# A change to a kernel

A Trainium2 kernel in Tile for eight cores. Each change is traced through the code before it is run; then its result is given, and at the end why.

## The inputs

From the reference program:

~~~python
kernel_name = 'mk_conv_attn_hybrid_d2_conv_nchw512_r2_1d8b85'
~~~

The reference program's inputs, by name, type and shape, before any split over the cores:

~~~text
x: bfloat16 [8, 256, 32, 32]
L0_conv_gn_w: bfloat16 [256]
L0_conv_gn_b: bfloat16 [256]
L0_conv_w_qkv: bfloat16 [768, 256]
L0_conv_b_qkv: bfloat16 [768]
L0_conv_w_proj: bfloat16 [256, 256]
L0_conv_b_proj: bfloat16 [256]
L1_attn_Wqk: bfloat16 [256, 512]
L1_attn_bqk: bfloat16 [512]
L1_attn_lepe_w: bfloat16 [256, 1, 3]
L1_attn_lepe_b: bfloat16 [256]
L1_ffn_fc1_w: bfloat16 [1024, 256]
L1_ffn_fc1_b: bfloat16 [1024]
L1_ffn_fc2_w: bfloat16 [128, 1024]
L1_ffn_fc2_b: bfloat16 [128]
~~~

## The kernel

This version passes the check below.

~~~python
import contextlib
import math
import numpy as np
import ml_dtypes
from concourse import bass, mybir
from concourse.libnrt import (
    TRN2_NUM_CORES_PER_NODE,
    PhysicalAddress,
    get_dma_mask_from_physical,
    logical_to_physical_core_id,
)
BF = mybir.dt.bfloat16
F32 = mybir.dt.float32
ACT = mybir.ActivationFunctionType
ALU = mybir.AluOpType
AX = mybir.AxisListType
def input_shard_spec():
    return {"x": (("core_a", "core_b", "hbm"), None, None, None)}
def _consts():
    p = np.arange(128)
    parts = {}
    parts["ident"] = np.eye(128)
    parts["gn"] = (p[:, None] // 8 == p[None, :] // 8) / 8.0
    c = np.eye(256) - 1.0 / 256
    parts["cen"] = np.concatenate([c[:128], c[128:]], axis=1)
    n, m = 128, 256
    pos = np.linspace(0.0, 1.0, m, dtype=np.float32) * np.float32(n - 1)
    i0 = np.clip(np.floor(pos).astype(np.int32), 0, n - 2)
    w = pos - i0
    g = np.zeros((m, n))
    ch = np.arange(m)
    for cp in range(m):
        g[cp, i0[cp]] += 0.5 * (1 - w[cp])
        g[cp, i0[cp] + 1] += 0.5 * w[cp]
    parts["g"] = np.concatenate([g[:128], g[128:]], axis=1)
    ll = 1.0 * (ch[:, None] // 2 == p[None, :])
    parts["ll"] = np.concatenate([ll[:128], ll[128:]], axis=1)
    parts["e"] = 0.5 * (ch[None, :] // 2 == p[:, None])
    parts["pair"] = -0.25 * (p[:, None] // 2 == p[None, :] // 2)
    parts["mask"] = 1.0 * (p[:, None] // 32 == p[None, :] // 32)
    parts["e4"] = 1.0 * ((p[:, None] == p[None, :] // 32))
    rot = np.zeros((128, 128))
    for d in range(128):
        if d % 32 < 16:
            rot[d, d + 16] = -1.0
        else:
            rot[d, d - 16] = 1.0
    parts["rot"] = rot
    parts["rott"] = rot.T
    inv = 1.0 / 10000.0 ** (np.arange(0, 32, 2) / 32.0)
    t = np.arange(1024)
    ang = t[:, None] * inv[None, :]
    parts["cosc"] = np.cos(ang).T[p % 16]
    parts["sinc"] = np.sin(ang).T[p % 16]
    parts["cost"] = np.cos(ang).reshape(8, 128, 16).transpose(1, 0, 2).reshape(128, 128)
    parts["sint"] = np.sin(ang).reshape(8, 128, 16).transpose(1, 0, 2).reshape(128, 128)
    parts = {k: parts[k] for k in ["ident", "gn", "mask", "e4"] + [k for k in parts if k not in ("ident", "gn", "mask", "e4")]}
    off = 0
    cols = {}
    for k, v in parts.items():
        cols[k] = (off, v.shape[1])
        off += v.shape[1]
    arr = np.concatenate([v.astype(np.float32) for v in parts.values()], axis=1)
    return np.ascontiguousarray(arr.astype(ml_dtypes.bfloat16)), cols
def kernel(tc, ins, outs):
    nc = tc.nc
    out = outs[0]
    arr, cols = _consts()
    cdram = nc.inline_tensor(arr, name="hyb_consts")
    scale = 1.0 / math.sqrt(32.0)
    with (
        tc.sbuf_pool(name="const", bufs=1) as cp,
        tc.sbuf_pool(name="big", bufs=1) as bp,
        tc.sbuf_pool(name="work", bufs=2) as wp,
    ):
        stages = contextlib.ExitStack()
        def banks(name, **bufs):
            stages.close()
            pp = stages.enter_context(tc.psum_pool(name=name, bufs=1))
            return lambda nm, tag="b": pp.tile([128, 512], F32, name=nm, tag=tag, bufs=bufs[tag])
        ps = banks("ps0", b=7, w=1)
        res = bp.tile([128, 2, 2, 512], BF, name="res")
        obuf = bp.tile([128, 2, 8, 2, 512], BF, name="obuf")
        EN = mybir.EngineType
        xs = bp.tile([128, 2, 1024], BF, name="xs", tag="sh_xs")
        xin = ins["x"][0].rearrange("(m p) h w -> p m (h w)", p=128)
        cst = cp.tile([128, arr.shape[1]], BF, name="cst")
        wq = bp.tile([128, 6, 256], BF, name="wq")
        st = cp.tile([16, 128], BF, name="st")
        two = lambda k: ins[k].rearrange("(a b) -> a b", b=128)
        bqkv = ins["L0_conv_b_qkv"].rearrange("(g h w) -> g h w", g=2, w=96)
        st3 = st[:].rearrange("r (h w) -> r h w", w=32)
        early = cols["cen"][0]
        nc.sync.dma_start(out=xs[:, 0, :], in_=xin[:, 0, :])
        nc.scalar.dma_start(out=xs[:, 1, :], in_=xin[:, 1, :])
        nc.sync.dma_start(out=cst[:, :early], in_=cdram[:, :early])
        nc.scalar.dma_start(out=st[0:2, :], in_=two("L0_conv_gn_w"))
        nc.sync.dma_start(out=wq[:], in_=ins["L0_conv_w_qkv"].rearrange("(b p) c -> p b c", p=128))
        nc.scalar.dma_start(out=st[2:4, :], in_=two("L0_conv_gn_b"))
        nc.scalar.preload_act_table_set("natural_log_exp_and_others")
        for g in range(2):
            nc.gpsimd.dma_start(out=st3[4 + g:5 + g], in_=bqkv[g:g + 1, :, 0:32])
            nc.gpsimd.dma_start(out=st3[6 + g:7 + g], in_=bqkv[g:g + 1, :, 32:64])
        bv = cp.tile([128, 256], BF, name="bv")
        nc.vector.memset(bv[:], 0.0)
        nc.gpsimd.dma_start(
            out=bv[0:1, :].rearrange("p (h w) -> p h w", w=32),
            in_=ins["L0_conv_b_qkv"].rearrange("(o h w) -> o h w", o=1, w=96)[:, :, 64:96],
        )
        nc.sync.dma_start(out=st[8:10, :], in_=two("L0_conv_b_proj"))
        nc.sync.dma_start(out=st[10:12, :], in_=two("L1_attn_lepe_b"))
        nc.sync.dma_start(out=st[12:13, :], in_=two("L1_ffn_fc2_b"))
        ones = cp.tile([128, 512], BF, name="ones")
        nc.vector.memset(ones[:], 1.0)
        onem = cp.tile([128, 128], BF, name="onem")
        nc.vector.memset(onem[:], 1.0 / 256)
        onek = cp.tile([128, 128], BF, name="onek")
        nc.vector.memset(onek[:], 1.0 / 1024)
        epsc = cp.tile([128, 3], F32, name="epsc")
        nc.vector.memset(epsc[:, 0:2], 1e-5)
        nc.vector.memset(epsc[:, 2:3], 1e-6)
        bk = cp.tile([128, 512], BF, name="bk")
        nc.vector.memset(bk[:], 0.0)
        def C(name, a=0, b=None):
            o, n = cols[name]
            return cst[:, o + a:o + (n if b is None else b)]
        ident = C("ident")
        mm = nc.tensor.matmul
        def evac(eng, out, in_):
            (nc.scalar.copy if eng is nc.scalar else eng.tensor_copy)(out=out, in_=in_)
        order = contextlib.ExitStack()
        order.enter_context(tc.manual_schedule(engines={EN.PE, EN.Activation, EN.DVE}))
        def warm_up(n):
            for _ in range(n):
                mm(warm, lhsT=ones[:, 0:128], rhs=ones[:], start=True, stop=True)
        warm = ps("warm", "w")[:]
        warm_up(9)
        gnf = cp.tile([128, 128], F32, name="gnf")
        nc.scalar.copy(out=gnf[:], in_=C("gn"))
        wT = bp.tile([128, 2, 3, 256], BF, name="wT")
        for k in range(2):
            for g in range(2):
                wtp = ps("wtp")
                for b in range(3):
                    mm(wtp[:, b * 128:(b + 1) * 128], lhsT=wq[:, 3 * g + b, k * 128:(k + 1) * 128], rhs=ident, start=True, stop=True)
                nc.scalar.copy(out=wT[:, k, :, g * 128:(g + 1) * 128].rearrange("p j (h w) -> p j h w", w=32), in_=wtp[:, 0:384].rearrange("p (h j w) -> p j h w", j=3, w=32))
        s6 = wp.tile([128, 2, 2, 6], F32, name="s6", bufs=1)
        mv = wp.tile([128, 2, 2], F32, name="mv", bufs=1)
        for m in range(2):
            for h in range(2):
                nc.vector.bn_stats(out=s6[:, m, h, :], in_=xs[:, m, h * 512:(h + 1) * 512])
            nc.vector.bn_aggr(out=mv[:, m, :], in_=s6[:, m, :, :].rearrange("p a b -> p (a b)"))
            nc.vector.scalar_tensor_tensor(out=mv[:, m, 1:2], in0=mv[:, m, 0:1], scalar=mv[:, m, 0:1], in1=mv[:, m, 1:2], op0=ALU.mult, op1=ALU.add)
        gp, cps = ps("gp"), ps("cps")
        mm(gp[:, 0:4], lhsT=gnf[:], rhs=mv[:].rearrange("p a b -> p (a b)"), start=True, stop=True)
        mm(cps[:, 0:13], lhsT=st[0:13, :], rhs=ident[0:13, 0:13], start=True, stop=True)
        gs = wp.tile([128, 2, 2], F32, name="gs", bufs=1)
        gv = wp.tile([128, 2], F32, name="gv", bufs=1)
        col = cp.tile([128, 24], F32, name="col")
        gA = wp.tile([128, 2], F32, name="gA", bufs=1)
        gB = wp.tile([128, 2], F32, name="gB", bufs=1)
        nc.vector.tensor_copy(out=gs[:].rearrange("p a b -> p (a b)"), in_=gp[:, 0:4])
        nc.vector.tensor_mul(out=gv[:], in0=gs[:, :, 0], in1=gs[:, :, 0])
        nc.vector.tensor_sub(out=gv[:], in0=gs[:, :, 1], in1=gv[:])
        nc.scalar.activation(out=gv[:], in_=gv[:], func=ACT.Ln, bias=epsc[:, 0:1])
        nc.scalar.activation(out=gv[:], in_=gv[:], func=ACT.Exp, scale=-0.5)
        nc.vector.tensor_copy(out=col[:, 0:13], in_=cps[:, 0:13])
        nc.vector.tensor_mul(out=gA[:], in0=gv[:], in1=col[:, 0:2])
        nc.vector.tensor_mul(out=gB[:], in0=gs[:, :, 0], in1=gA[:])
        nc.vector.tensor_sub(out=gB[:], in0=col[:, 2:4], in1=gB[:])
        xn = bp.tile([128, 2, 1024], BF, name="xn", tag="sh_xn")
        for m in range(2):
            nc.vector.tensor_scalar(out=xn[:, m, :], in0=xs[:, m, :], scalar1=gA[:, m:m + 1], scalar2=gB[:, m:m + 1], op0=ALU.mult, op1=ALU.add)
        warm_up(10)
        wpj = bp.tile([128, 2, 256], BF, name="wpj")
        wqk = bp.tile([128, 2, 512], BF, name="wqk")
        f1 = bp.tile([128, 8, 256], BF, name="f1", tag="sh_f1")
        f2 = bp.tile([128, 1024], BF, name="f2")
        lw = cp.tile([2, 384], BF, name="lw")
        st2 = cp.tile([8, 128], BF, name="st2")
        nc.sync.dma_start(out=cst[:, early:], in_=cdram[:, early:])
        nc.sync.dma_start(out=wpj[:], in_=ins["L0_conv_w_proj"].rearrange("(b p) c -> p b c", p=128))
        nc.sync.dma_start(out=f1[:], in_=ins["L1_ffn_fc1_w"].rearrange("(b p) c -> p b c", p=128))
        nc.sync.dma_start(out=f2[:], in_=ins["L1_ffn_fc2_w"][:, :])
        nc.sync.dma_start(out=lw[:], in_=ins["L1_attn_lepe_w"].rearrange("(a b) o k -> a (b o k)", a=2))
        nc.sync.dma_start(out=st2[:], in_=two("L1_ffn_fc1_b"))
        nc.sync.dma_start(out=bk[0:1, :], in_=ins["L1_attn_bqk"].rearrange("(o c) -> o c", o=1))
        nc.sync.dma_start(out=wqk[:], in_=ins["L1_attn_Wqk"].rearrange("(b p) c -> p b c", p=128))
        xb = bp.tile([128, 2, 1024], BF, name="xb")
        xbl = bp.tile([128, 2, 1024], BF, name="xbl")
        qk = bp.tile([128, 2, 2, 1024], BF, name="qk", tag="sh_qk")
        kz = [bp.tile([128, 4, 1024], BF, name="kz", tag="sh_kz%d" % g) for g in range(2)]
        for g in range(2):
            nc.gpsimd.memset(kz[g][:], 0.0)
        vt = bp.tile([128, 8, 256], BF, name="vt", tag="sh_vt")
        fac = cp.tile([128, 2], F32, name="fac")
        flag = cp.tile([4, 2], BF, name="flag")
        H = [slice(0, 512), slice(512, 1024)]
        def proj(p, j, g, h):
            for k in range(2):
                mm(p, lhsT=wT[:, k, j, g * 128:(g + 1) * 128], rhs=xn[:, k, H[h]], start=(k == 0), stop=(k == 1))
        def proj_evac(eng, p, j, g, sl):
            bias = col[:, 4 + 2 * j + g:5 + 2 * j + g]
            if eng is nc.scalar:
                nc.scalar.activation(out=qk[:, j, g, sl], in_=p, func=ACT.Identity, bias=bias)
            else:
                nc.vector.tensor_scalar(out=qk[:, j, g, sl], in0=p, scalar1=bias, scalar2=scale if j == 0 else 1.0, op0=ALU.add, op1=ALU.mult)
        def proj_v(tt, p):
            for t in range(2):
                sl = p[:, t * 256:(t + 1) * 256]
                tok = (tt * 2 + t) * 128
                for k in range(2):
                    mm(sl, lhsT=xn[:, k, tok:tok + 128], rhs=wT[:, k, 2, :], start=(k == 0), stop=False)
                mm(sl, lhsT=ones[:, 0:128], rhs=bv[:], start=False, stop=True)
        vscale = 64.0
        def proj_v_evac(tt, n, p):
            nc.scalar.activation(out=vt[:, tt * 2:tt * 2 + 2 * n, :], in_=p.rearrange("p (t c) -> p t c", c=256), func=ACT.Copy, scale=vscale)
        class Bound:
            def __init__(self, g):
                self.g = g
            def bank(self):
                return psa("nn", 0) if self.g == 0 else ps("nn")
            def squares(self):
                self.x2 = []
                for j in range(2):
                    x2 = wp.tile([128, 1024], BF, name="x2", tag="sq")
                    if self.g == 0:
                        nc.scalar.activation(out=x2[:], in_=qk[:, j, self.g, :], func=ACT.Square)
                    else:
                        nc.vector.tensor_mul(out=x2[:], in0=qk[:, j, self.g, :], in1=qk[:, j, self.g, :])
                    self.x2.append(x2)
            def norms(self):
                self.p = p = self.bank()
                for j in range(2):
                    for b in range(8):
                        mm(p[:, (j * 8 + b) * 4:(j * 8 + b) * 4 + 4], lhsT=self.x2[j][:, b * 128:(b + 1) * 128], rhs=C("mask")[:, 0:128:32], start=True, stop=True)
            def max1(self):
                self.n8 = wp.tile([128, 2, 4], BF, name="n8")
                nc.vector.tensor_reduce(out=self.n8[:], in_=self.p[:, 0:64].rearrange("p (j b h) -> p j h b", j=2, b=8), axis=AX.X, op=ALU.max)
            def turn(self):
                if self.g:
                    self.p = self.bank()
                for j in range(2):
                    mm(self.p[0:4, 64 + j * 128:64 + (j + 1) * 128], lhsT=self.n8[:, j, :], rhs=ident, start=True, stop=True)
            def max2(self):
                g = self.g
                n2 = wp.tile([4, 4], F32, name="n2")
                self.f4 = wp.tile([4, 1], BF, name="f4")
                nc.vector.tensor_reduce(out=n2[:, 0:2], in_=self.p[0:4, 64:320].rearrange("p (j t) -> p j t", j=2), axis=AX.X, op=ALU.max)
                nc.vector.tensor_scalar(out=n2[:, 2:3], in0=n2[:, 0:1], scalar1=n2[:, 1:2], scalar2=4096.0 / 6400.0, op0=ALU.mult, op1=ALU.mult)
                nc.vector.tensor_scalar(out=n2[:, 3:4], in0=n2[:, 2:3], scalar1=4096.0, scalar2=1.0, op0=ALU.max, op1=ALU.mult)
                nc.vector.reciprocal(out=n2[:, 3:4], in_=n2[:, 3:4])
                nc.vector.tensor_scalar(out=self.f4[:], in0=n2[:, 3:4], scalar1=4096.0, scalar2=1.0, op0=ALU.mult, op1=ALU.mult)
                nc.vector.tensor_scalar(out=flag[:, g:g + 1], in0=n2[:, 2:3], scalar1=4096.0, scalar2=1.0, op0=ALU.is_gt, op1=ALU.mult)
            def spread(self):
                if self.g:
                    self.p = self.bank()
                mm(self.p[:, 400:401], lhsT=C("e4")[0:4, :], rhs=self.f4[:], start=True, stop=True)
            def apply(self):
                g = self.g
                nc.vector.tensor_copy(out=fac[:, g:g + 1], in_=self.p[:, 400:401])
                for sl in (slice(0, 256), slice(256, 1024)) if g == 0 else (slice(0, 1024),):
                    for hh in (2, 3, 0, 1) if g == 0 else range(4):
                        r = slice(32 * hh, 32 * hh + 32)
                        nc.vector.tensor_scalar(out=kz[g][r, hh, sl], in0=qk[r, 1, g, sl], scalar1=fac[r, g:g + 1], scalar2=1.0, op0=ALU.mult, op1=ALU.mult)
        a_sb = bp.tile([128, 2, 1024], BF, name="a_sb")
        def a_evac(eng, g, sl, p):
            if eng is nc.scalar:
                nc.scalar.activation(out=a_sb[:, g, sl], in_=p, func=ACT.Copy, scale=1.0 / vscale)
            else:
                nc.vector.tensor_scalar(out=a_sb[:, g, sl], in0=p, scalar1=1.0 / vscale, scalar2=1.0, op0=ALU.mult, op1=ALU.mult)
        def scores(ksrc, g, js, hh):
            s = ps("sc")
            r = slice(32 * hh, 32 * hh + 32)
            for h in range(2):
                mm(s[:, H[h]], lhsT=ksrc[r, js], rhs=qk[r, 0, g, H[h]], start=True, stop=True)
            return s
        def scores_z(g, js, hh):
            s = ps("sc")
            for h in range(2):
                mm(s[:, H[h]], lhsT=kz[g][:, hh, js], rhs=qk[:, 0, g, H[h]], start=True, stop=True)
            return s
        def blk():
            e4 = wp.tile([128, 4, 1024], BF, name="e4", bufs=4)
            z4 = wp.tile([128, 4], F32, name="z4", bufs=5)
            rz = wp.tile([128, 4], F32, name="rz", bufs=5)
            return e4, z4, rz
        def expo(b, hh, s, bias=None, accum=False):
            kw = {}
            if bias is not None:
                kw["bias"] = bias
            if accum:
                kw["accum_out"] = b[1][:, hh:hh + 1]
            nc.scalar.activation(out=b[0][:, hh, :], in_=s[:], func=ACT.Exp, **kw)
        def row_max(nm, hh, s):
            nc.vector.tensor_reduce(out=nm[:, hh:hh + 1], in_=s[:], axis=AX.X, op=ALU.max, negate=True)
        def tree(b):
            h1 = wp.tile([128, 2, 512], BF, name="h1", tag="w4", bufs=2)
            h2 = wp.tile([128, 512], BF, name="h2", bufs=2)
            h3 = wp.tile([128, 3, 128], BF, name="h3", bufs=2)
            nc.gpsimd.tensor_add(out=h2[:], in0=b[0][:, 2, 0:512], in1=b[0][:, 2, 512:1024])
            nc.vector.tensor_add(out=h1[:], in0=b[0][:, 0:2, 0:512], in1=b[0][:, 0:2, 512:1024])
            nc.gpsimd.tensor_add(out=h2[:, 0:256], in0=h2[:, 0:256], in1=h2[:, 256:512])
            nc.vector.tensor_add(out=h1[:, :, 0:256], in0=h1[:, :, 0:256], in1=h1[:, :, 256:512])
            nc.gpsimd.tensor_add(out=h3[:, 2, :], in0=h2[:, 0:128], in1=h2[:, 128:256])
            nc.vector.tensor_add(out=h3[:, 0:2, :], in0=h1[:, :, 0:128], in1=h1[:, :, 128:256])
            nc.vector.tensor_reduce(out=b[1][:, 0:3], in_=h3[:], axis=AX.X, op=ALU.add)
        def norm_v(b, g, js):
            nc.vector.reciprocal(out=b[2][:], in_=b[1][:])
            vn = wp.tile([128, 4, 32], BF, name="vn", bufs=5)
            nc.vector.tensor_tensor(out=vn[:], in0=vt[:, js, g * 128:(g + 1) * 128].rearrange("p o (h w) -> p (o h) w", w=32), in1=b[2][:].unsqueeze(2).to_broadcast([128, 4, 32]), op=ALU.mult)
            return vn
        def weigh(pa, b, vn, first, last):
            for h in range(2):
                for hh in range(4):
                    mm(pa[h][32 * hh:32 * hh + 32, :], lhsT=vn[:, hh, :], rhs=b[0][:, hh, H[h]], start=first, stop=last, tile_position=(0, 32 * hh), skip_group_check=True)
        wpT = bp.tile([128, 2, 512], BF, name="wpT")
        f1t = bp.tile([128, 2, 1024], BF, name="f1t", tag="sh_f1t")
        f1e = bp.tile([128, 1024], BF, name="f1e")
        w2x = bp.tile([128, 8, 2, 128], BF, name="w2x")
        dg = cp.tile([128, 3, 2, 128], BF, name="dg")
        gb = cp.tile([128, 8], F32, name="gb")
        ob = cp.tile([128, 2], F32, name="ob")
        xbc = bp.tile([128, 2, 1024], BF, name="xbc")
        flagi = cp.tile([1, 1], mybir.dt.int32, name="flagi")
        def prep_x():
            for m in range(2):
                nc.gpsimd.tensor_scalar(out=xb[:, m, :], in0=xs[:, m, :], scalar1=col[:, 8 + m:9 + m], scalar2=1.0, op0=ALU.add, op1=ALU.mult)
            for m in range(2):
                nc.gpsimd.tensor_scalar(out=xbl[:, m, :], in0=xb[:, m, :], scalar1=col[:, 10 + m:11 + m], scalar2=1.0, op0=ALU.add, op1=ALU.mult)
        def prep_small():
            b2 = wp.tile([128, 1], BF, name="b2", bufs=1)
            nc.gpsimd.tensor_copy(out=b2[:], in_=col[:, 12:13])
            p = ps("smp")
            lw3 = lw[:].rearrange("a (b k) -> a b k", k=3)
            for j in range(3):
                mm(p[:, 2 * j:2 + 2 * j], lhsT=lw3[:, :, j], rhs=ident[0:2, 0:2], start=True, stop=True)
            mm(p[:, 8:16], lhsT=st2[:], rhs=ident[0:8, 0:8], start=True, stop=True)
            for m in range(2):
                mm(p[:, 16 + m:17 + m], lhsT=bk[0:1, m * 128:(m + 1) * 128], rhs=ones[0:1, 0:1], start=True, stop=True)
                mm(p[:, 18 + m:19 + m], lhsT=C("e", m * 128, m * 128 + 128), rhs=b2[:], start=True, stop=True)
            mm(p[0:1, 600:602], lhsT=ones[0:4, 0:1], rhs=flag[:], start=True, stop=True)
            yield
            nc.vector.tensor_copy(out=col[:, 13:19], in_=p[:, 0:6])
            nc.vector.tensor_copy(out=gb[:], in_=p[:, 8:16])
            nc.vector.tensor_scalar(out=col[:, 19:21], in0=p[:, 16:18], scalar1=-1.0, scalar2=1.0, op0=ALU.mult, op1=ALU.mult)
            nc.vector.tensor_copy(out=ob[:], in_=p[:, 18:20])
            nc.vector.tensor_scalar(out=col[:, 21:23], in0=p[:, 16:18], scalar1=1.0, scalar2=1.0, op0=ALU.add, op1=ALU.mult)
            fl = wp.tile([1, 1], F32, name="fl", bufs=1)
            nc.vector.tensor_reduce(out=fl[:], in_=p[0:1, 600:602], axis=AX.X, op=ALU.add)
            nc.vector.tensor_copy(out=flagi[:], in_=fl[:])
            for j in range(3):
                for m in range(2):
                    nc.gpsimd.tensor_scalar(out=dg[:, j, m, :], in0=ident, scalar1=col[:, 13 + 2 * j + m:14 + 2 * j + m], scalar2=1.0, op0=ALU.mult, op1=ALU.mult)
        def prep_wp(k):
            p = ps("wpp")
            for kk in range(2):
                mm(p[:, 512:768], lhsT=wpj[:, kk, k * 128:(k + 1) * 128], rhs=C("cen", kk * 256, kk * 256 + 256), start=(kk == 0), stop=(kk == 1))
            for kk in range(2):
                mm(p[:, kk * 128:(kk + 1) * 128], lhsT=wpj[:, kk, k * 128:(k + 1) * 128], rhs=ident, start=True, stop=True)
            yield
            nc.vector.tensor_copy(out=wpT[:, k, :].rearrange("p (a b) -> p a b", a=2), in_=p[:].rearrange("p (a b) -> p a b", a=2)[:, :, 0:256])
        def prep_f1t(k):
            p = ps("f1p")
            for b in range(8):
                mm(p[:, b * 128:(b + 1) * 128], lhsT=f1[:, b, k * 128:(k + 1) * 128], rhs=ident, start=True, stop=True)
            yield
            nc.vector.tensor_copy(out=f1t[:, k, :], in_=p[:])
        def prep_f1e():
            p = ps("f1ep")
            for h in range(2):
                for k in range(2):
                    mm(p[:, H[h]], lhsT=C("g", k * 128, k * 128 + 128), rhs=f1t[:, k, H[h]], start=(k == 0), stop=(k == 1))
            yield
            nc.vector.tensor_copy(out=f1e[:], in_=p[:])
        def prep_w2x(h):
            p = ps("w2p")
            for b in range(4):
                mm(p[:, b * 128:(b + 1) * 128], lhsT=f2[:, (4 * h + b) * 128:(4 * h + b + 1) * 128], rhs=ident, start=True, stop=True)
            yield
            nc.vector.tensor_scalar(
                out=w2x[:, 4 * h:4 * h + 4].rearrange("p b m (c two) -> p (b m c) two", two=2),
                in0=p[:, 0:512].unsqueeze(2).to_broadcast([128, 512, 2]), scalar1=0.5, scalar2=1.0, op0=ALU.mult, op1=ALU.mult,
            )
        def prep_xbc(m):
            p = ps("xbcp")
            for h in range(2):
                for k in range(2):
                    mm(p[:, h * 512:(h + 1) * 512], lhsT=C("cen", k * 256 + m * 128, k * 256 + m * 128 + 128), rhs=xb[:, k, h * 512:(h + 1) * 512], start=(k == 0), stop=(k == 1))
            yield
            nc.vector.tensor_copy(out=xbc[:, m, :], in_=p[:])
        y1 = bp.tile([128, 2, 1026], BF, name="y1")
        nc.gpsimd.memset(y1[:, :, 0:1], 0.0)
        nc.gpsimd.memset(y1[:, :, 1025:1026], 0.0)
        for h in range(2):
            for j in range(2):
                p = ps("pqk")
                proj(p[:], j, 0, h)
                proj_evac((nc.vector, nc.scalar)[j], p[:], j, 0, H[h])
        stages.close()
        pp = stages.enter_context(tc.psum_pool(name="ps1", bufs=1))
        ps = lambda nm: pp.tile([128, 1024], F32, name=nm, tag="s", bufs=3)
        psa = lambda nm, h: pp.tile([128, 512], F32, name=nm, tag="a%d" % h, bufs=1)
        k0 = qk[:, 1, 0, :]
        B0, B1 = Bound(0), Bound(1)
        b = blk()
        nm = wp.tile([128, 4], F32, name="nm", bufs=2)
        js = slice(0, 128)
        s = [scores(k0, 0, js, hh) for hh in range(2)]
        B0.squares()
        row_max(nm, 0, s[0])
        expo(b, 0, s[0], nm[:, 0:1], True)
        row_max(nm, 1, s[1])
        expo(b, 1, s[1], nm[:, 1:2], True)
        pv2 = ps("pv2")
        for t in range(2):
            proj_v(2 + t, pv2[:, H[t]])
        B0.norms()
        pv1 = psa("pv1", 1)
        proj_v(1, pv1)
        B0.max1()
        B0.turn()
        pv0 = ps("pv0")
        proj_v(0, pv0[:, 0:512])
        B0.max2()
        B0.spread()
        B0.apply()
        proj_v_evac(2, 2, pv2[:])
        proj_v_evac(1, 1, pv1[:])
        proj_v_evac(0, 1, pv0[:, 0:512])
        for hh in (2, 3):
            expo(b, hh, scores_z(0, js, hh), accum=True)
        prep_x()
        def proj1(j):
            p = ps("pqk1")
            for h in range(2):
                proj(p[:, H[h]], j, 1, h)
            yield
            proj_evac(nc.vector, p[:], j, 1, slice(0, 1024))
            if j == 1:
                B1.squares()
        def bound1():
            B1.norms()
            yield
            B1.max1()
            yield
            B1.turn()
            yield
            B1.max2()
            yield
            B1.spread()
            yield
            B1.apply()
        bound1 = bound1()
        side = {
            1: [proj1(0)], 2: [proj1(1)], 3: [bound1], 4: [bound1, prep_wp(0)], 5: [bound1], 6: [prep_wp(1)], 7: [prep_f1t(0)],
            8: [prep_f1t(1)], 9: [prep_xbc(0)], 10: [prep_xbc(1)], 11: [prep_f1e()], 12: [prep_w2x(0)], 13: [prep_w2x(1)], 14: [prep_small()],
        }
        whole = (0, 14, 15)
        blks = {0: b}
        vns = {}
        pas = {}
        waiting = []
        def av(i):
            g, j = divmod(i, 8)
            if j == 0:
                pas[g] = [psa("pa", h) for h in range(2)]
            weigh(pas[g], blks.pop(i), vns.pop(i), j == 0, j == 7)
        def vnorm(i, before=()):
            for fn in before:
                next(fn, None)
            if i not in whole:
                tree(blks[i])
            vns[i] = norm_v(blks[i], i // 8, slice(i % 8, i % 8 + 1))
        for i in range(1, 16):
            g, j = divmod(i, 8)
            b = blks[i] = blk()
            js = slice(j * 128, (j + 1) * 128)
            s = [scores_z(g, js, hh) for hh in range(2)]
            done, waiting = waiting, side.get(i, [])
            if i > 1:
                vnorm(i - 1, done)
            for hh in range(2):
                expo(b, hh, s[hh], accum=i in whole or hh == 3)
            if i == 1:
                vnorm(0)
            if i >= 3:
                av(i - 3)
                if i == 10:
                    for h in range(2):
                        a_evac(nc.vector, 0, H[h], pas[0][h][:])
            for hh in (2, 3):
                s1 = scores_z(g, js, hh)
                expo(b, hh, s1, accum=i in whole or hh == 3)
            for fn in waiting:
                next(fn)
        warm = ps("warm")[:, 0:512]
        av(13)
        warm_up(3)
        av(14)
        warm_up(2)
        vnorm(15)
        av(15)
        for h in range(2):
            a_evac((nc.vector, nc.scalar)[h], 1, H[h], pas[1][h][:])
        order.close()
        bad = nc.values_load(flagi[0:1, 0:1], min_val=0, max_val=256)
        with tc.If(bad > 0):
            for g in range(2):
                acc = wp.tile([128, 1024], F32, name="acc", tag="w4", bufs=2)
                nc.vector.memset(acc[:], 0.0)
                with tc.For_i(0, 8) as j:
                    b = blk()
                    nm = wp.tile([128, 4], F32, name="nm", bufs=2)
                    kb = wp.tile([128, 128], BF, name="kb", bufs=2)
                    nc.vector.tensor_copy(out=kb[:], in_=qk[:, 1, g, bass.ds(j * 128, 128)])
                    for hh in range(4):
                        s1 = scores(kb, g, slice(0, 128), hh)
                        row_max(nm, hh, s1)
                        expo(b, hh, s1, nm[:, hh:hh + 1], True)
                    pa = [psa("pax", h) for h in range(2)]
                    weigh(pa, b, norm_v(b, g, bass.ds(j, 1)), True, True)
                    for h in range(2):
                        nc.vector.tensor_add(out=acc[:, H[h]], in0=acc[:, H[h]], in1=pa[h][:])
                nc.vector.tensor_scalar(out=a_sb[:, g, :], in0=acc[:], scalar1=1.0 / vscale, scalar2=1.0, op0=ALU.mult, op1=ALU.mult)
        ps = banks("ps2", b=5, u=2, w=1)
        order = contextlib.ExitStack()
        order.enter_context(tc.manual_schedule(engines={EN.PE, EN.Activation, EN.DVE, EN.Pool}))
        qcs = bp.tile([128, 2, 2, 1024], BF, name="qcs", tag="sh_qk")
        qc, qs_ = qcs[:, 0], qcs[:, 1]
        kv_ = bp.tile([128, 2, 8, 256], BF, name="kv_", tag="sh_kz0")
        kt, vv = kv_[:, 0], kv_[:, 1]
        qu = bp.tile([128, 2, 2, 1024], BF, name="qu", tag="sh_kz1")
        qn, uu = qu[:, 0], qu[:, 1]
        kc = bp.tile([128, 8, 256], BF, name="kc", tag="sh_f1")
        ks = bp.tile([128, 8, 256], BF, name="ks", tag="sh_f1t")
        t2 = bp.tile([128, 2, 1024], BF, name="t2", tag="sh_xn")
        w2 = bp.tile([128, 2, 1024], BF, name="w2", tag="sh_xs")
        tap = bp.tile([128, 2, 512], BF, name="tap")
        M12 = wp.tile([128, 2, 2, 128], BF, name="M12", bufs=1)
        bd = wp.tile([128, 2, 128], BF, name="bd", bufs=1)
        km = wp.tile([128, 2], F32, name="km", bufs=1)
        ab = wp.tile([128, 2, 2, 128], BF, name="ab", bufs=1)
        mask = C("mask")
        maskk = wp.tile([128, 128], BF, name="maskk", bufs=1)
        nc.gpsimd.tensor_scalar(out=maskk[:], in0=mask, scalar1=1.0 / 1024, scalar2=1.0, op0=ALU.mult, op1=ALU.mult)
        N = range(2)
        def warm_up(n, w=None):
            w = ps("warm", "w") if w is None else w
            for _ in range(n):
                mm(w[:], lhsT=ones[:, 0:128], rhs=ones[:], start=True, stop=True)
        f32h = lambda nm: wp.tile([128, 512], F32, name=nm, tag="f32h", bufs=6)
        bfh = lambda nm: wp.tile([128, 512], BF, name=nm, tag="bfh", bufs=6)
        def square(pc):
            sq = bfh("sq")
            nc.scalar.activation(out=sq[:], in_=pc[:], func=ACT.Square)
            return sq
        def variance(sq):
            pv = ps("pvar", "w")
            for m in N:
                mm(pv[:], lhsT=onem[:], rhs=sq[m][:], start=(m == 0), stop=(m == 1))
            return pv
        def rstd(pv):
            rs = f32h("rs")
            nc.scalar.activation(out=rs[:], in_=pv[:], func=ACT.Ln, bias=epsc[:, 0:1])
            nc.scalar.activation(out=rs[:], in_=rs[:], func=ACT.Exp, scale=-0.5)
            return rs
        def scaled(dst, pc, rs):
            nc.vector.tensor_tensor(out=dst, in0=pc[:], in1=rs[:], op=ALU.mult)
        def elu_relu(src, m=None):
            u = f32h("u")
            nc.scalar.activation(out=u[:], in_=src[:], func=ACT.Relu, scale=-1.0, **({} if m is None else {"bias": col[:, 19 + m:20 + m]}))
            return u
        def elu_exp(u):
            e = bfh("eu")
            nc.scalar.activation(out=e[:], in_=u[:], func=ACT.Exp, scale=-1.0)
            return e
        def elu1(dst, src, e, m=None):
            nc.vector.scalar_tensor_tensor(out=dst, in0=src[:], scalar=1.0 if m is None else col[:, 21 + m:22 + m], in1=e[:], op0=ALU.add, op1=ALU.max)
        def centred(n, m):
            pc = ps("pc")
            mm(pc[:], lhsT=ident, rhs=xbc[:, m, H[n]], start=True, stop=False)
            for k in N:
                mm(pc[:], lhsT=wpT[:, k, 256 + m * 128:256 + m * 128 + 128], rhs=a_sb[:, k, H[n]], start=False, stop=(k == 1))
            return pc
        def keys(b):
            pk = ps("pk")
            for t in N:
                tok = 1 + b * 256 + t * 128
                o = pk[:, t * 256:(t + 1) * 256]
                for k in N:
                    mm(o, lhsT=y1[:, k, tok:tok + 128], rhs=wqk[:, k, 256:512], start=(k == 0), stop=False)
                mm(o, lhsT=ones[:, 0:128], rhs=bk[:, 256:512], start=False, stop=True)
            return pk
        def values(b):
            pv = ps("pvv")
            for t in N:
                tok = 1 + b * 256 + t * 128
                for k in N:
                    mm(pv[:, t * 256 + k * 128:t * 256 + (k + 1) * 128], lhsT=y1[:, k, tok:tok + 128], rhs=ident, start=True, stop=True)
            return pv
        def flat(t, b):
            return t[:, 2 * b:2 * b + 2, :].rearrange("p t c -> p (t c)")
        def queries(n, m):
            pq = ps("pq")
            for k in N:
                mm(pq[:], lhsT=wqk[:, k, m * 128:(m + 1) * 128], rhs=y1[:, k, 1 + n * 512:513 + n * 512], start=(k == 0), stop=(k == 1))
            return pq
        def rope_k(eng, dst, b, table):
            t2_ = slice(b * 2, b * 2 + 2)
            tab = C(table, b * 32, b * 32 + 32).rearrange("p (t w) -> p t w", w=16).unsqueeze(2).to_broadcast([128, 2, 16, 16])
            eng.tensor_mul(out=dst[:, t2_, :].rearrange("p t (h w) -> p t h w", w=16), in0=kt[:, t2_, :].rearrange("p t (h w) -> p t h w", w=16), in1=tab)
        def rope_q(eng, dst, n, m, table):
            eng.tensor_mul(out=dst[:, m, H[n]], in0=qn[:, m, H[n]], in1=C(table, n * 512, n * 512 + 512))
        def stream(n, m):
            pr = ps("pr", "u")
            for k in N:
                mm(pr[:], lhsT=wpT[:, k, m * 128:m * 128 + 128], rhs=a_sb[:, k, H[n]], start=(k == 0), stop=(k == 1))
            yield
            nc.vector.tensor_tensor(out=uu[:, m, H[n]], in0=pr[:], in1=xbl[:, m, H[n]], op=ALU.add)
        def resid(n, m):
            pu = ps("pu", "u")
            for j in (0, 2):
                mm(pu[:], lhsT=dg[:, j, m, :], rhs=y1[:, m, n * 512 + j:n * 512 + j + 512], start=(j == 0), stop=False)
            yield pu
            mm(pu[:], lhsT=ident, rhs=uu[:, m, H[n]], start=False, stop=True)
        def middle(n, m):
            nc.gpsimd.tensor_scalar(out=tap[:, m, :], in0=y1s(n)[m], scalar1=col[:, 15 + m:16 + m], scalar2=1.0, op0=ALU.mult, op1=ALU.mult)
            nc.gpsimd.tensor_add(out=uu[:, m, H[n]], in0=uu[:, m, H[n]], in1=tap[:, m, :])
        def y1s(n):
            return [y1[:, m, 1 + n * 512:513 + n * 512] for m in N]
        pc = [[None] * 2, [None] * 2]
        sq = [[None] * 2, [None] * 2]
        for m in N:
            pc[0][m] = centred(0, m)
            sq[0][m] = square(pc[0][m])
        st00, st01, st10, st11 = streams = [stream(n, m) for n in N for m in N]
        next(st00)
        next(st00, None)
        pv0 = variance(sq[0])
        rs0 = rstd(pv0)
        for m in N:
            pc[1][m] = centred(1, m)
            sq[1][m] = square(pc[1][m])
        next(st01)
        next(st10)
        for m in N:
            scaled(y1s(0)[m], pc[0][m], rs0)
        pv1 = variance(sq[1])
        next(st01, None)
        next(st10, None)
        for m in N:
            middle(0, m)
        lls = [bfh("lls") for _ in N]
        hg = wp.tile([128, 2, 8, 256], BF, name="hg", tag="e4", bufs=4)
        def denom(n, m):
            pd = ps("pd")
            mm(pd[:], lhsT=bd[:, m, :], rhs=qn[:, m, H[n]], start=True, stop=True)
            return pd
        def inverse(pds):
            zls, zbs = [], []
            for pd in pds:
                zl = f32h("zl")
                nc.scalar.activation(out=zl[:], in_=pd[:], func=ACT.Ln, bias=epsc[:, 2:3])
                zls.append(zl)
            for zl in zls:
                zb = bfh("zb")
                nc.scalar.activation(out=zb[:], in_=zl[:], func=ACT.Exp, scale=-1.0)
                zbs.append(zb)
            return zbs
        def linear(n, m):
            pt = ps("pt")
            mm(pt[:], lhsT=M12[:, m, 0, :], rhs=qc[:, m, H[n]], start=True, stop=False)
            mm(pt[:], lhsT=M12[:, m, 1, :], rhs=qs_[:, m, H[n]], start=False, stop=True)
            return pt
        def attend(pt, zb):
            tz = f32h("tz")
            nc.vector.tensor_tensor(out=tz[:], in0=pt[:], in1=zb[:], op=ALU.mult)
            return tz
        def add_linear(n, m, tz, pu):
            nc.vector.tensor_tensor(out=t2[:, m, H[n]], in0=pu[:], in1=tz[:], op=ALU.add)
        def centred2(pcs, n, k):
            for m in N:
                mm(pcs[m][:], lhsT=C("cen", k * 256 + m * 128, k * 256 + m * 128 + 128), rhs=t2[:, k, H[n]], start=(k == 0), stop=(k == 1))
        def ln2_out(n, pcs, rs):
            y2 = [bfh("y2") for _ in N]
            for m in N:
                scaled(y2[m][:], pcs[m], rs)
            return y2
        def parity(y2, m, i, a=0, b=256):
            return y2[m][:].rearrange("p (i two) -> p i two", two=2)[:, a:b, i]
        def low(n, y2):
            p = ps("pll")
            for k in N:
                for i in N:
                    mm(p[:, 0:256], lhsT=C("ll", k * 128, k * 128 + 128), rhs=parity(y2, k, i), start=(k == 0 and i == 0), stop=(k == 1 and i == 1))
            evac(nc.vector, lls[n][:, 0:256], p[:, 0:256])
        def plus(n, y2):
            for m in N:
                nc.gpsimd.tensor_add(out=w2[:, m, H[n]], in0=t2[:, m, H[n]], in1=y2[m][:])
        pq = [[None] * 2, [None] * 2]
        eq = [[None] * 2, [None] * 2]
        pvv = [None] * 4
        def copy_v(b):
            nc.scalar.copy(out=flat(vv, b), in_=pvv[b][:])
        def query(n, m):
            pq[n][m] = queries(n, m)
        def query_out(n, m):
            elu1(qn[:, m, H[n]], pq[n][m], eq[n][m], m)
        pu = [[None] * 2, [None] * 2]
        rs1 = f32h("rs")
        nc.scalar.activation(out=rs1[:], in_=pv1[:], func=ACT.Ln, bias=epsc[:, 0:1])
        for b in range(4):
            pk = keys(b)
            pvv[b] = values(b)
            u = elu_relu(pk)
            if b == 0:
                next(st11)
                next(st11, None)
                nc.scalar.activation(out=rs1[:], in_=rs1[:], func=ACT.Exp, scale=-0.5)
                for m in N:
                    scaled(y1s(1)[m], pc[1][m], rs1)
            else:
                copy_v(b - 1)
            ek = elu_exp(u)
            elu1(flat(kt, b), pk, ek)
            rope_k(nc.vector, kc, b, "cost")
            rope_k(nc.vector if b == 3 else nc.gpsimd, ks, b, "sint")
        query(0, 0)
        query(0, 1)
        g00, g01, g10, g11 = [resid(n, m) for n in N for m in N]
        pu[0][0] = next(g00)
        next(g00, None)
        pkm = ps("pkm", "w")
        for m in N:
            ms = slice(m * 128, (m + 1) * 128)
            for t in range(8):
                mm(pkm[:, m:m + 1], lhsT=kt[:, t, ms], rhs=onek[:, 0:1], start=(t == 0), stop=(t == 7))
        query(1, 0)
        query(1, 1)
        u00 = elu_relu(pq[0][0], 0)
        copy_v(3)
        eq[0][0] = elu_exp(u00)
        u01 = elu_relu(pq[0][1], 1)
        u10 = elu_relu(pq[1][0], 0)
        eq[0][1] = elu_exp(u01)
        eq[1][0] = elu_exp(u10)
        u11 = elu_relu(pq[1][1], 1)
        eq[1][1] = elu_exp(u11)
        query_out(0, 0)
        rope_q(nc.gpsimd, qs_, 0, 0, "sinc")
        nc.vector.tensor_copy(out=km[:], in_=pkm[:, 0:2])
        for m in N:
            nc.vector.tensor_scalar(out=bd[:, m, :], in0=mask, scalar1=km[:, m:m + 1], scalar2=1.0, op0=ALU.mult, op1=ALU.mult)
        rope_q(nc.vector, qc, 0, 0, "cosc")
        pkv = ps("pkv")
        for m in N:
            ms = slice(m * 128, (m + 1) * 128)
            for i, l in enumerate((kc, ks)):
                for t in range(8):
                    mm(pkv[:, m * 256 + i * 128:m * 256 + (i + 1) * 128], lhsT=l[:, t, ms], rhs=vv[:, t, ms], start=(t == 0), stop=(t == 7))
        query_out(0, 1)
        rope_q(nc.gpsimd, qs_, 0, 1, "sinc")
        rope_q(nc.vector, qc, 0, 1, "cosc")
        pd0 = [denom(0, m) for m in N]
        nc.vector.tensor_mul(out=ab[:].rearrange("p m i c -> p (m i) c"), in0=pkv[:].rearrange("p (a c) -> p a c", c=128), in1=maskk[:].unsqueeze(1).to_broadcast([128, 4, 128]))
        query_out(1, 0)
        rope_q(nc.gpsimd, qs_, 1, 0, "sinc")
        pm = ps("pm", "w")
        for m in N:
            o = pm[:, m * 256:m * 256 + 128]
            mm(o, lhsT=ident, rhs=ab[:, m, 0, :], start=True, stop=False)
            mm(o, lhsT=C("rott"), rhs=ab[:, m, 1, :], start=False, stop=True)
            o = pm[:, m * 256 + 128:m * 256 + 256]
            mm(o, lhsT=C("rot"), rhs=ab[:, m, 0, :], start=True, stop=False)
            mm(o, lhsT=ident, rhs=ab[:, m, 1, :], start=False, stop=True)
        zb0 = inverse(pd0)
        query_out(1, 1)
        rope_q(nc.gpsimd, qs_, 1, 1, "sinc")
        for m in N:
            middle(1, m)
        nc.vector.tensor_copy(out=M12[:].rearrange("p m a b -> p (m a b)"), in_=pm[:])
        pu[0][1] = next(g01)
        next(g01, None)
        pt0 = [linear(0, m) for m in N]
        pd1 = [denom(1, m) for m in N]
        zb1 = inverse(pd1)
        for m in N:
            rope_q(nc.vector, qc, 1, m, "cosc")
        for m in N:
            add_linear(0, m, attend(pt0[m], zb0[m]), pu[0][m])
        pt1 = [linear(1, m) for m in N]
        pu[1][0] = next(g10)
        next(g10, None)
        pc2 = [[ps("pc2") for _ in N], None]
        centred2(pc2[0], 0, 0)
        centred2(pc2[0], 0, 1)
        sq0 = [square(pc2[0][m]) for m in N]
        pu[1][1] = next(g11)
        next(g11, None)
        pv0 = variance(sq0)
        tz1 = [attend(pt1[m], zb1[m]) for m in N]
        for m in N:
            add_linear(1, m, tz1[m], pu[1][m])
        rs0 = rstd(pv0)
        wt = ps("warm")
        pc2[1] = [ps("pc2", "u") for _ in N]
        for k in N:
            centred2(pc2[1], 1, k)
        sq1 = [square(pc2[1][m]) for m in N]
        y20 = ln2_out(0, pc2[0], rs0)
        warm_up(3, wt)
        pv1 = variance(sq1)
        rs1 = rstd(pv1)
        nc.scalar.preload_act_table_set("gelu_and_others")
        warm_up(3, wt)
        low(0, y20)
        plus(0, y20)
        y21 = ln2_out(1, pc2[1], rs1)
        pos = [None, None]
        y2s = [y20, y21]
        def fc1(n, bb):
            p = ps("ph")
            mm(p[:, 0:256], lhsT=f1e[:, bb * 128:(bb + 1) * 128], rhs=lls[n][:, 0:256], start=True, stop=True)
            nc.scalar.activation(out=hg[:, n, bb, :], in_=p[:, 0:256], func=ACT.Gelu, bias=gb[:, bb:bb + 1])
        def fc2(n, bb):
            if bb == 0:
                pos[n] = [ps("po", "u") for m in N] if n == 0 else [ps("po", "w"), ps("po")]
                for m in N:
                    for i in N:
                        mm(pos[n][m][:, 0:256], lhsT=C("pair"), rhs=parity(y2s[n], m, i), start=(i == 0), stop=False)
            for m in N:
                mm(pos[n][m][:, 0:256], lhsT=w2x[:, bb, m, :], rhs=hg[:, n, bb, :], start=False, stop=(bb == 7))
        def finish(n):
            for m in N:
                nc.vector.scalar_tensor_tensor(
                    out=res[:, n, m, :].rearrange("p (i two) -> p i two", two=2),
                    in0=pos[n][m][:, 0:256].unsqueeze(2).to_broadcast([128, 256, 2]),
                    scalar=ob[:, m:m + 1],
                    in1=w2[:, m, H[n]].rearrange("p (i two) -> p i two", two=2),
                    op0=ALU.add, op1=ALU.add,
                )
        for bb in range(4):
            fc1(0, bb)
        warm_up(2, wt)
        for bb in range(4, 7):
            fc1(0, bb)
            fc2(0, bb - 4)
        low(1, y21)
        fc1(0, 7)
        for bb in range(3, 6):
            fc2(0, bb)
        plus(1, y21)
        fc1(1, 0)
        fc2(0, 6)
        fc1(1, 1)
        fc2(0, 7)
        finish(0)
        for bb in range(2, 8):
            fc1(1, bb)
            fc2(1, bb - 2)
        for bb in range(6, 8):
            fc2(1, bb)
        finish(1)
        order.close()
        stages.close()
        ov = out.rearrange("r (m p) h w -> p r m (h w)", p=128)
        both = slice(0, 2)
        pieces = [(0, slice(0, 1)), (0, slice(1, 2)), (1, both)]
        leave = [
            (0, 0, 1), (1, 0, 1), (0, 1, 2), (0, 2, 3), (0, 4, 5), (1, 1, 2), (0, 5, 7), (0, 3, 4), (1, 4, 6), (0, 7, 8), (1, 2, 4), (1, 6, 8),
            (2, 0, 1), (2, 1, 2), (2, 4, 5), (2, 2, 3), (2, 5, 6), (2, 6, 7), (2, 3, 4), (2, 7, 8),
        ]
        with tc.collective(replica_groups=[list(range(8))], shared_outs=[obuf[:]], sems=7 * len(pieces)) as cc:
            for arm in tc.SwitchCoreId([mybir.EngineType.Pool, mybir.EngineType.SP], n=TRN2_NUM_CORES_PER_NODE):
                me = arm.logical % 8
                node = arm.node_id_4
                root = logical_to_physical_core_id(arm.logical - me, node)
                pa = PhysicalAddress.from_phys(root, node_id=node)
                mask_ = get_dma_mask_from_physical(arm.pa.phys, root)
                if me:
                    for i, (n, ch) in enumerate(pieces):
                        cc.remote_dma(
                            obuf[:, n, me, ch].rearrange("p m c -> p (m c)"), res[:, n, ch].rearrange("p m c -> p (m c)"),
                            remote_sem=cc.sems[i * 7 + me - 1], pid=pa.pnc, routing_id=pa.rid, dma_engine_mask=mask_,
                        )
                else:
                    cc.wait_entry_barrier(synchronizes=[obuf[:]])
                    for i, a, b in leave:
                        n, ch = pieces[i]
                        if not a:
                            nc.sync.dma_start(out=ov[:, 0, ch, H[n]], in_=res[:, n, ch])
                            continue
                        for r in range(a, b):
                            sender = logical_to_physical_core_id(arm.logical + r, node)
                            inc = bin(get_dma_mask_from_physical(sender, root)).count("1")
                            cc.wait_inc(cc.sems[i * 7 + r - 1], inc, acquire=[obuf[:, n, r, ch]])
                        nc.sync.dma_start(out=ov[:, a:b, ch, H[n]], in_=obuf[:, n, a:b, ch])
~~~

## The check

Each version is built for the chip and then run in the instruction-level simulator with its race detector on. The run must end, and the outputs must be finite and agree with the reference within bounds. A version can fail by a data race, a semaphore race, a deadlock, NaN or inf, wrong values, a read of memory that it has not written, or a refusal by the build. The simulator fills memory that was never written with NaN and refuses most reads of bytes that still belong to an earlier tile. Tile gives a tile its slot at its first write; tiles of one tag take their slots in the order in which the code first writes them, while other ready work may be reordered; a deadlock over slots is found when the kernel is built. The race detector takes semaphore waits and drains, with what follows from them, as order. Queue order serves between TensorE's matmuls and transposes, except in the row-tile case below; on another engine it does not order a compute instruction's write after an earlier compute instruction's read, whatever the distance. It also counts as data races, when nothing orders them, two engines on one PSUM bank and 32-partition quadrant, reads included; two matmuls from different row tiles of one tiling mode into one bank and quadrant; and two Pool instructions in which different Q7 cores both read or both write the same 16 partitions, the cores being counted from each operand's start partition. A wait on an engine's compute instruction covers its earlier compute instructions. Most reads of SBUF or PSUM bytes last written under another tensor's name are refused, padding included.

## Change 1, to the kernel above

~~~diff
--- before.py
+++ after.py
@@ -79,8 +79,9 @@
             pp = stages.enter_context(tc.psum_pool(name=name, bufs=1))
             return lambda nm, tag="b": pp.tile([128, 512], F32, name=nm, tag=tag, bufs=bufs[tag])
         ps = banks("ps0", b=7, w=1)
-        res = bp.tile([128, 2, 2, 512], BF, name="res")
-        obuf = bp.tile([128, 2, 8, 2, 512], BF, name="obuf")
+        cuts = [(0, 256), (256, 512), (512, 1024)]
+        res = [bp.tile([128, 2, b - a], BF, name="res%d" % a) for a, b in cuts]
+        obuf = [bp.tile([128, 8, 2, b - a], BF, name="obuf%d" % a) for a, b in cuts]
         EN = mybir.EngineType
         xs = bp.tile([128, 2, 1024], BF, name="xs", tag="sh_xs")
         xin = ins["x"][0].rearrange("(m p) h w -> p m (h w)", p=128)
@@ -817,61 +818,69 @@
         low(0, y20)
         plus(0, y20)
         y21 = ln2_out(1, pc2[1], rs1)
-        pos = [None, None]
         y2s = [y20, y21]
-        def fc1(n, bb):
+        chunks = [(0, 0, 128), (0, 128, 256), (1, 0, 256)]
+        pos = [None] * 3
+        def fc1(c, bb):
+            n, a, b = chunks[c]
             p = ps("ph")
-            mm(p[:, 0:256], lhsT=f1e[:, bb * 128:(bb + 1) * 128], rhs=lls[n][:, 0:256], start=True, stop=True)
-            nc.scalar.activation(out=hg[:, n, bb, :], in_=p[:, 0:256], func=ACT.Gelu, bias=gb[:, bb:bb + 1])
-        def fc2(n, bb):
+            mm(p[:, 0:b - a], lhsT=f1e[:, bb * 128:(bb + 1) * 128], rhs=lls[n][:, a:b], start=True, stop=True)
+            nc.scalar.activation(out=hg[:, n, bb, a:b], in_=p[:, 0:b - a], func=ACT.Gelu, bias=gb[:, bb:bb + 1])
+        def fc2(c, bb):
+            n, a, b = chunks[c]
             if bb == 0:
-                pos[n] = [ps("po", "u") for m in N] if n == 0 else [ps("po", "w"), ps("po")]
+                pos[c] = [ps("po", "w"), ps("po")] if c == 1 else [ps("po", "u") for m in N]
                 for m in N:
                     for i in N:
-                        mm(pos[n][m][:, 0:256], lhsT=C("pair"), rhs=parity(y2s[n], m, i), start=(i == 0), stop=False)
+                        mm(pos[c][m][:, 0:b - a], lhsT=C("pair"), rhs=parity(y2s[n], m, i, a, b), start=(i == 0), stop=False)
             for m in N:
-                mm(pos[n][m][:, 0:256], lhsT=w2x[:, bb, m, :], rhs=hg[:, n, bb, :], start=False, stop=(bb == 7))
-        def finish(n):
+                mm(pos[c][m][:, 0:b - a], lhsT=w2x[:, bb, m, :], rhs=hg[:, n, bb, a:b], start=False, stop=(bb == 7))
+        def finish(c):
+            n, a, b = chunks[c]
             for m in N:
+                sl = slice(n * 512 + 2 * a, n * 512 + 2 * b)
                 nc.vector.scalar_tensor_tensor(
-                    out=res[:, n, m, :].rearrange("p (i two) -> p i two", two=2),
-                    in0=pos[n][m][:, 0:256].unsqueeze(2).to_broadcast([128, 256, 2]),
+                    out=res[c][:, m, :].rearrange("p (i two) -> p i two", two=2),
+                    in0=pos[c][m][:, 0:b - a].unsqueeze(2).to_broadcast([128, b - a, 2]),
                     scalar=ob[:, m:m + 1],
-                    in1=w2[:, m, H[n]].rearrange("p (i two) -> p i two", two=2),
+                    in1=w2[:, m, sl].rearrange("p (i two) -> p i two", two=2),
                     op0=ALU.add, op1=ALU.add,
                 )
         for bb in range(4):
             fc1(0, bb)
-        warm_up(2, wt)
-        for bb in range(4, 7):
+        for bb in range(4, 8):
             fc1(0, bb)
             fc2(0, bb - 4)
-        low(1, y21)
-        fc1(0, 7)
-        for bb in range(3, 6):
-            fc2(0, bb)
-        plus(1, y21)
         fc1(1, 0)
+        fc2(0, 4)
+        fc1(1, 1)
+        fc2(0, 5)
+        fc1(1, 2)
         fc2(0, 6)
-        fc1(1, 1)
         fc2(0, 7)
         finish(0)
+        low(1, y21)
+        plus(1, y21)
+        for bb in range(3, 8):
+            fc1(1, bb)
+            fc2(1, bb - 3)
+        fc1(2, 0)
+        fc2(1, 5)
+        fc1(2, 1)
+        fc2(1, 6)
+        fc2(1, 7)
+        finish(1)
         for bb in range(2, 8):
-            fc1(1, bb)
-            fc2(1, bb - 2)
+            fc1(2, bb)
+            fc2(2, bb - 2)
         for bb in range(6, 8):
-            fc2(1, bb)
-        finish(1)
+            fc2(2, bb)
+        finish(2)
         order.close()
         stages.close()
         ov = out.rearrange("r (m p) h w -> p r m (h w)", p=128)
-        both = slice(0, 2)
-        pieces = [(0, slice(0, 1)), (0, slice(1, 2)), (1, both)]
-        leave = [
-            (0, 0, 1), (1, 0, 1), (0, 1, 2), (0, 2, 3), (0, 4, 5), (1, 1, 2), (0, 5, 7), (0, 3, 4), (1, 4, 6), (0, 7, 8), (1, 2, 4), (1, 6, 8),
-            (2, 0, 1), (2, 1, 2), (2, 4, 5), (2, 2, 3), (2, 5, 6), (2, 6, 7), (2, 3, 4), (2, 7, 8),
-        ]
-        with tc.collective(replica_groups=[list(range(8))], shared_outs=[obuf[:]], sems=7 * len(pieces)) as cc:
+        leave = [(0, r, r + 1) for r in (0, 1, 2, 4, 5, 6, 3, 7)] + [(1, 0, 1), (1, 1, 2), (1, 2, 3), (1, 4, 6), (1, 3, 4), (1, 6, 8)] + [(2, r, r + 1) for r in (0, 1, 2, 4, 5, 6, 3, 7)]
+        with tc.collective(replica_groups=[list(range(8))], shared_outs=[o[:] for o in obuf], sems=7 * len(cuts)) as cc:
             for arm in tc.SwitchCoreId([mybir.EngineType.Pool, mybir.EngineType.SP], n=TRN2_NUM_CORES_PER_NODE):
                 me = arm.logical % 8
                 node = arm.node_id_4
@@ -879,20 +888,20 @@
                 pa = PhysicalAddress.from_phys(root, node_id=node)
                 mask_ = get_dma_mask_from_physical(arm.pa.phys, root)
                 if me:
-                    for i, (n, ch) in enumerate(pieces):
+                    for i in range(len(cuts)):
                         cc.remote_dma(
-                            obuf[:, n, me, ch].rearrange("p m c -> p (m c)"), res[:, n, ch].rearrange("p m c -> p (m c)"),
+                            obuf[i][:, me].rearrange("p m c -> p (m c)"), res[i][:].rearrange("p m c -> p (m c)"),
                             remote_sem=cc.sems[i * 7 + me - 1], pid=pa.pnc, routing_id=pa.rid, dma_engine_mask=mask_,
                         )
                 else:
-                    cc.wait_entry_barrier(synchronizes=[obuf[:]])
+                    cc.wait_entry_barrier(synchronizes=[o[:] for o in obuf])
                     for i, a, b in leave:
-                        n, ch = pieces[i]
+                        sl = slice(*cuts[i])
                         if not a:
-                            nc.sync.dma_start(out=ov[:, 0, ch, H[n]], in_=res[:, n, ch])
+                            nc.sync.dma_start(out=ov[:, 0, :, sl], in_=res[i][:])
                             continue
                         for r in range(a, b):
                             sender = logical_to_physical_core_id(arm.logical + r, node)
                             inc = bin(get_dma_mask_from_physical(sender, root)).count("1")
-                            cc.wait_inc(cc.sems[i * 7 + r - 1], inc, acquire=[obuf[:, n, r, ch]])
-                        nc.sync.dma_start(out=ov[:, a:b, ch, H[n]], in_=obuf[:, n, a:b, ch])
+                            cc.wait_inc(cc.sems[i * 7 + r - 1], inc, acquire=[obuf[i][:, r]])
+                        nc.sync.dma_start(out=ov[:, a:b, :, sl], in_=obuf[i][:, a:b])
~~~

### Trace

1. The hunks in order.
 - Allocation: `res` becomes three tiles [128, 2, 256], [128, 2, 256], [128, 2, 512]. `obuf` becomes three tiles with a rank axis of 8. The names are `res0`, `res256`, `res512`, `obuf0`, `obuf256` and `obuf512`.
 - Tail of the MLP: `fc1`, `fc2` and `finish` take a chunk index. `lls` and `hg` are sliced by `a:b`, `w2` by `sl`, and the tiles of PSUM tags `b`, `u`, `w` by `0:b - a`. `warm_up(2, wt)` goes. `low(1, y21)` and `plus(1, y21)` move behind `finish(0)`.
 - Collective: `pieces` goes, `leave` is new, `shared_outs` has three entries, and there are `7 * len(cuts)` = 21 semaphores.
 - Arms: sends, barrier, waits and output DMAs index `obuf[i]` and `res[i]`.

2. Space. Old `res` is 2·2·512·2 = 4096 B per partition; the new tiles are 1024 + 1024 + 2048 = 4096. Old `obuf` is 32768; the new ones are 8192 + 8192 + 16384 = 32768. The total does not grow. In a pool of `bufs=1`, would the three tiles of a list share one slot? Each is given its own name, and `kz`, whose list repeats one name, passes explicit tags. Distinct names give distinct slots.

3. Geometry of the chunks. Chunk 0 is pairs 0:128, so `sl` = 0:256 and `res[0][:, m, :]` has 256 columns = 128 pairs. Chunk 1 gives `sl` = 256:512. Chunk 2 gives 512:1024 with 256 pairs. These equal `cuts`. `parity(y2s[n], m, i, a, b)` uses the existing `a`, `b` parameters and yields 128, 128 and 256 columns, which matches `pos[c][m][:, 0:b - a]`. The `finish` operands agree, for chunks 0 and 1: out [128, 128, 2], in0 broadcast to [128, 128, 2], in1 from 256 columns of `w2`. It has one PSUM tensor input and one SBUF one, which is legal on VectorE.

4. Loop coverage. `fc1(0, ·)`: 0-3, then 4-7. `fc2(0, ·)`: 0-3 in that loop, then 4, 5, 6, 7. `fc1(1, ·)`: 0, 1, 2, then 3-7; `fc2(1, ·)`: 0-4, then 5, 6, 7. `fc1(2, ·)`: 0, 1, then 2-7; `fc2(2, ·)`: 0-5, then 6, 7. Every accumulation starts with the pair matmuls and ends at bb = 7. Each `fc2(c, bb)` follows its `fc1(c, bb)`, so each `hg` slice is written before it is read.

5. PSUM slots. `pos[0]` takes both `u` slots, last held by `pc2[1]`, whose readers `square` and `ln2_out(1, …)` come earlier in code. `pos[1][0]` takes `w`, last held by `pv1`, read by `rstd`. `pos[1][1]` takes one of five `b` slots, leaving four for `ph` and `pll`. `pos[2]` takes `u` again: could PE wait on a `finish(0)` that itself waits on later PE work? Of PE's work `finish(0)` needs only `fc2(0, 7)` and what was issued before it, and it precedes `finish(1)` on DVE; `fc2(2, 0)` comes after both in code. No cycle.

6. First-write order in tag `b`. At bb = 3, `fc1(1, 3)` writes `ph`, then `fc2(1, 0)` writes `pos[1][0]` and `pos[1][1]`; the next `ph` comes after. A `ph` is freed by its Gelu, and that needs nothing later on PE. `wt` was never read; its last matmul is now the second `warm_up(3, wt)`, which frees its slot sooner. Each tile fills its own bank, so a start flag clears no other group's written-bits: on this point the Trainium skill's PSUM page says a first matmul clears the bits of the whole bank over the quadrants it writes.

7. The move of `low(1, y21)`. Who writes `lls[1]` before `fc1(2, 0)`? `low(1, y21)` does, after `finish(0)` and before it. Its evacuation on DVE queues behind `finish(0)`, whose inputs are all earlier. Tag `bfh` has six slots: at that point `y20` (2), `lls[0]`, `y21` (2) and `lls[1]` are live, exactly six. `y20` now lives until `fc2(1, 0)`, later than before, yet six slots still hold the six tiles, and `sq1` ended at `variance(sq1)`. `lls[1]` can therefore be written without `y20` being freed. The count is full but closed.

8. Pool and `w2`. `plus(0, y20)` writes columns 0:512 before `finish(0)` and `finish(1)` read them. `plus(1, y21)` writes 512:1024 before `finish(2)`. Pool runs nothing between that depends on them.

9. Does Gelu of chunk 1 collide with chunk 0's reads of `hg`? Columns 128:256 and 0:128 are disjoint, and Tile tracks the rest.

10. Sends. `obuf[i][:, me]` is [128, 2, w], merged to [128, 2w]; `res[i][:]` has the same shape: 512, 512 and 1024 elements. The `(m c)` axes are contiguous in each. Semaphore `i * 7 + me - 1` runs 0 to 20, one increment source each, and the root waits on `i * 7 + r - 1` for the mask's bit count. No two sends share one.

11. `leave`. Piece 0 covers ranks 0, 1, 2, 4, 5, 6, 3, 7; piece 1 covers 0, 1, 2, 4-5, 3, 6-7; piece 2 covers all eight. Each (piece, rank) is waited for once and stored once. Is any `obuf` range stored before its wait? The `for r in range(a, b)` loop acquires both ranks of (1, 4, 6) and (1, 6, 8) first.

12. DMA shape. (1, 4, 6) is [128, 2, 2, 256], with two ranks and two halves at once, which no earlier store had. On the SBUF side r, m and c are contiguous (512, 256, 1). On the DRAM side the steps are r = 262144 and m = 131072, so r and m fold into one axis of 4. Partitions come from dim 0 on the SBUF side, as the DMA page of the Trainium skill requires, so the addresses are right. Whether the builder folds the axes is not printed, and nothing printed refuses four dims.

13. Entry barrier and sharing. `wait_entry_barrier(synchronizes=[o[:] for o in obuf])` names the same three tensors as `shared_outs`. The `acquire` ranges lie in the tensor that the remote write names, so no name mismatch arises. `both` and `pieces` have no remaining user.

14. Weighing. No fault was followed to an end. The riskiest new access is the grouped four-axis store of (1, 4, 6), closed as far as printed by its foldable strides and the waits in `for r in range(a, b)`; second is the full `bfh` tag, closed by its count of six. The forecast is that the version passes.

Verdict before the run: it passes the check (chance of passing: 85 in 100).

### Result

The version passed the check.

## Why change 1 passed

A near version deadlocked:

~~~text
concourse.bass_interp.DeadlockException: Deadlock detected!
Tile obuf_110 (needed by I-1796, InstRemoteDMABroadcastHostgenTriggerAnt from kernel.py::883) is waiting for a slot of tag 'obuf' (without tag= or offset=, a tile's tag is its name) of pool 'big' (bufs=1); all of that tag's slots are held by obuf_109.
Tile obuf_111 (needed by I-1796, InstRemoteDMABroadcastHostgenTriggerAnt from kernel.py::883) is waiting for a slot of tag 'obuf' (without tag= or offset=, a tile's tag is its name) of pool 'big' (bufs=1); all of that tag's slots are held by obuf_109.
[cut]
~~~

From that version to this one:

~~~diff
--- before.py
+++ after.py
@@ -81,6 +81,6 @@
         ps = banks("ps0", b=7, w=1)
         cuts = [(0, 256), (256, 512), (512, 1024)]
-        res = [bp.tile([128, 2, b - a], BF, name="res") for a, b in cuts]
-        obuf = [bp.tile([128, 8, 2, b - a], BF, name="obuf") for a, b in cuts]
+        res = [bp.tile([128, 2, b - a], BF, name="res%d" % a) for a, b in cuts]
+        obuf = [bp.tile([128, 8, 2, b - a], BF, name="obuf%d" % a) for a, b in cuts]
         EN = mybir.EngineType
         xs = bp.tile([128, 2, 1024], BF, name="xs", tag="sh_xs")
~~~

The likeliest breaking place is the pair of lists that turn one buffer into three. Pool `big` is opened with `bufs=1`, and by the near version's message a tile given neither `tag=` nor `offset=` has its name as its tag. So `name="res%d" % a` and `name="obuf%d" % a`, with `a` = 0, 256 and 512, give six tags with one slot each. All three pieces can be live together, in the same bytes as before: 4096 and 32768 per partition.

In the near version the three tiles of the second list were all named `"obuf"`. The message says `obuf_110` and `obuf_111`, both needed by I-1796, a remote DMA trigger, wait for the tag's only slot, held by `obuf_109`. Likely that trigger needs all three because `shared_outs` lists them together, while `obuf_109` is released only after the root's later output DMAs. The first list there shared `"res"` in the same way; the printed part of the message does not name it. Only these two lines differ between the versions.

The rule (tag = name, one slot) comes from the message and the code's `bufs=1`. Tile found that deadlock while building, so no program existed. The pass is a simulator result; a run on the chip is not run.

The trace in hindsight. Step 2 decided it: it asked whether the tiles of a list share a slot and answered "Distinct names give distinct slots", with `kz` and its explicit tags as evidence. The near run confirms it. One clause is false: step 11 says that each (piece, rank) is waited for once, but rank 0 takes the `if not a` branch, where the root stores its own `res[i]` and `continue` skips the wait. The verdict does not rest on it.

The recounts hold: bytes 4096 and 32768, semaphores 0 to 20, `bfh` full at six, DRAM steps 262144 and 131072. Step 12 left open how the builder treats the four-axis store, which rests on unprinted lines; the pass settles that it is accepted with right values. Step 14 ranked that store as riskiest, while the near run broke at the names.

To carry over. When one tile is split into a list of tiles in a pool with `bufs=1`, and the tiles are given no `bufs=` or `offset=` of their own, check that each has its own name or tag whenever they must be live together, since a tile without `tag=` or `offset=` takes its name as its tag.
